# A change to a kernel

A Trainium2 kernel in raw Bass. Each change is traced through the code before it is run; then its result is given, and at the end why.

## The inputs

From the reference program:

~~~python
kernel_name = 'mk_audio_tower_d1_tok_audfeat512_r4_ddf76b'
~~~

The reference program's inputs, by name, type and shape:

~~~text
x: float32 [128, 750, 64]
L0_tok_w_off: float32 [32, 64, 16]
L0_tok_b_off: float32 [32]
L0_tok_w_def: float32 [128, 64, 16]
L0_tok_b_def: float32 [128]
L0_tok_cls_token: float32 [1, 1, 128]
L0_attn_Wq: float32 [128, 128]
L0_attn_Wk: float32 [128, 128]
L0_attn_Wv: float32 [128, 128]
L0_attn_W1: float32 [16, 256]
L0_attn_b1: float32 [16]
L0_attn_W2: float32 [1, 16]
L0_attn_b2: float32 [1]
L0_ffn_gate_w: float32 [8, 128]
L0_ffn_w1: float32 [8, 128, 128]
L0_ffn_b1: float32 [8, 128]
L0_ffn_w2: float32 [8, 128, 128]
L0_ffn_b2: float32 [8, 128]
L0_ffn_sw1: float32 [128, 128]
L0_ffn_sb1: float32 [128]
L0_ffn_sw2: float32 [128, 128]
L0_ffn_sb2: float32 [128]
~~~

## The kernel

This version passes the check below. Parts that the changes do not touch are left out, as marked.

~~~python
import concourse.bass as bass
from concourse import mybir
from contextlib import ExitStack
B, L, C = 128, 750, 64
K = 16
W = L // K
D = 128
S = W + 1
NB = 8
GB = 6
UNITS = B // NB
LP = 768
WP = LP // K
NG = 4
BP = NB // 2
GP = GB // 2
WG = WP // 16
NBLK = BP * WG
GBLK = GP * WG
XCOLS = 32 * NBLK
GCOLS = 32 * GBLK
TOK = GCOLS + 2 * W
COLS = NB * S
KP = K // 2
CH = LP // 128
HW = W * NG
H = 16
E = 8
RT = 94
RN = COLS // RT
OBLK = -(-COLS // 32)
OLAST = COLS - 32 * (OBLK - 1)
QG = 6
# ... lines 34 to 42 stand in the diff
    ("w1e", [128, 9 * 128]), ("w2e", [128, 9 * 128]), ("fb1", [128, 9]), ("sel", [72, E * 128]), ("b2col", [128, 1]),
    ("b2rep", [72, 128]), ("b2mask", [72, 3]), ("sb2", [128, 1]),
]
NFIRST = 6
AHEAD = {"m": 0, "e": 0, "r": -1, "f": -2, "g": -2, "d": -2, "c": 1, "b": 1, "n": 1, "h": 2, "k": 1, "a": 3, "p": 3, "q": 3,
         "y": 3, "t": 4, "x": 4}
# ... lines 49 to 55 stand in the diff
END_ORDER = {}
def wait(eng, sem, n):
    if isinstance(n, int) and n <= 0:
        return
    eng.wait_ge(sem, n)
class Chain:
    def __init__(self, eng, sem):
        self.eng, self.sem, self.base, self.n = eng, sem, 0, 0
    def __call__(self, ins):
        ins.then_inc(self.sem, 1)
        self.n += 1
        self.eng.wait_ge(self.sem, self.base + self.n)
    def mark(self):
        self.at = self.n
    def loop(self, i, first, per):
        self.outer = self.base + self.n
        self.base, self.n = self.outer + (i - first) * per, 0
    def end(self, trips, per):
        assert self.n == per, (self.n, per)
        self.base, self.n = self.outer + trips * per, 0
def audio_tower(nc, x, consts, rows, pw, est, out):
    fp32, bf16, i32 = mybir.dt.float32, mybir.dt.bfloat16, mybir.dt.int32
    ALU, ACT, AX = mybir.AluOpType, mybir.ActivationFunctionType, mybir.AxisListType
    ctx = ExitStack()
    with ctx:
        def sb(name, shape, dt=fp32):
            return ctx.enter_context(nc.sbuf_tensor(name, shape, dt))
        def sem(name):
            return ctx.enter_context(nc.semaphore(name))
        TH = sb("TH", [128, S, S])
        THf = TH[:, :, :].rearrange("p k q -> p (k q)")
        staged = {"sel": THf[0:72, 0:E * 128], "b2rep": THf[0:72, E * 128:E * 128 + 128]}
        b2r = THf[0:72, E * 128 + 128:E * 128 + 256]
        cs = {name: staged[name] if name in staged else sb("c_" + name, shape) for name, shape in CONSTS}
        ident, center = cs["ident"], cs["center"]
        wof = cs["wof"][:, :].rearrange("p (k o) -> p k o", o=32)
        wdef = cs["wdef"][:, :].rearrange("p (k d) -> p k d", d=D)
        w1e = cs["w1e"][:, :].rearrange("p (e f) -> p e f", f=128)
        w2e = cs["w2e"][:, :].rearrange("p (e f) -> p e f", f=128)
        base = cs["base"][:, :].rearrange("p (t n) -> p t n", n=4)
        identb = sb("identb", [128, 128], bf16)
        selb = sb("selb", [72, E, 128], bf16)
# ... lines 98 to 100 left out
        mean1 = sb("mean1", [128, 1])
        tables = sb("tables", [128, 1])
        scoreB = sb("scoreB", [128, 128])
        w1pad = sb("w1pad", [128, 2, 2, 32])
        w2blk = sb("w2blk", [128, 32])
        pe_b = sb("pe_b", [128, S])
        cls_pe = sb("cls_pe", [128, 1])
        xt = sb("xt", [128, NBLK, 4 * C])
# ... lines 109 to 122 stand in the diff
        PXB = [sb(f"PXB{p}", [128, NG * WP * 8]) for p in range(2)]
        WYB = [sb(f"WYB{p}", [128, WP * 8]) for p in range(2)]
        XN = [sb(f"XN{p}", [128, 2, CH * C]) for p in range(2)]
        HT = [sb(f"HT{p}", [128, CH // 2, NG, HW]) for p in range(2)]
        h0 = [sb(f"h0{p}", [128, NB, S]) for p in range(2)]
        SQHC = sb("SQHC", [128, 2 * COLS])
        SQ = [SQHC[:, 0:COLS], sb("SQ1", [128, COLS])[:, :]]
        HC = [SQHC[:, COLS:2 * COLS], sb("HC1", [128, COLS])[:, :]]
# ... lines 131 to 133 left out
        var = sb("var", [RT, RN])
        nt_ = sb("nt_", [RT, RN])
        ry = sb("ry", [RT, RN])
        ishift = sb("ishift", [RT, RN], i32)
        diag = [sb(f"diag{i}", [RT, RN, RT]) for i in range(2)]
# ... lines 139 to 141 left out
        SC = sb("SC", [S, NB, 64])
        smx = sb("smx", [S, NB])
        ssum = sb("ssum", [S, NB])
        sinv = sb("sinv", [S, NB])
        PT = sb("PT", [128, NB // 2, 2 * S])
        h1 = [sb(f"h1{p}", [128, COLS]) for p in range(2)]
        lg = sb("lg", [RT, RN, E])
        eg = sb("eg", [RT, RN, E])
        gmx = sb("gmx", [RT, RN])
        gp = sb("gp", [RT, RN, E])
        gsum = sb("gsum", [RT, RN])
# ... lines 153 to 159 stand in the diff
        cres = sb("cres", [RT, RN, E])
        cT = sb("cT", [72, COLS], bf16)
        HS = sb("HS", [128, 32 * OBLK])
        HE = [sb(f"HE{i}", [128, COLS]) for i in range(4)]
        GE = [sb(f"GE{i}", [128, COLS]) for i in range(4)]
        h2 = HS
        OUTS = [sb(f"OUTS{p}", [128, OBLK, 32]) for p in range(2)]
        bank = [ctx.enter_context(nc.psum_tensor(f"bank{i}", [128, 512], fp32)) for i in range(8)]
        bank3b = bank[3][:, :].bitcast(bf16)
        prod = bank[1][:, 0:WG * 2 * C].rearrange("p (k c) -> p k c", c=C)
        awp = bank[1][:, 384:384 + GBLK * 8].rearrange("p (k s) -> p k s", s=2)
        HCB, LNB = (6, 5), (7, 5)
        def cols(t):
            return bank[t][:, 0:COLS]
        const_in, zeroed, psum_zeroed, setup_psum, setup_mats, dve_consts = (
            sem(n) for n in ("const_in", "zeroed", "psum_zeroed", "setup_psum", "setup_mats", "dve_consts"))
        blk_in, lneg_in = sem("blk_in"), sem("lneg_in")
        ident_in, first_in = sem("ident_in"), sem("first_in")
        est_full, est_ready, est_out, est_in = sem("est_full"), sem("est_ready"), sem("est_out"), sem("est_in")
        x_in = [sem(f"x_in{j}") for j in range(BP)]
# ... lines 180 to 187 stand in the diff
        hc_full, sq_ready, hc_ready, var_full, diag_ready, rstd_full, z_ready = (
            [sem(f"{n}{i}") for i in range(2)] for n in ("hc_full", "sq_ready", "hc_ready", "var_full", "diag_ready", "rstd_full", "z_ready"))
        hqk_full, y_full, y_ready, v_full, v_ready, add_ready, th_ready = (
            sem(n) for n in ("hqk_full", "y_full", "y_ready", "v_full", "v_ready", "add_ready", "th_ready"))
        s_full, sc_ready, exp_ready, p_ready, pt_full, pt_ready, av_full, h1_ready = (
            sem(n) for n in ("s_full", "sc_ready", "exp_ready", "p_ready", "pt_full",
                             "pt_ready", "av_full", "h1_ready"))
        gl_full, lg_ready, gexp_ready, c_ready, ct_full, ct_ready = (
            sem(n) for n in ("gl_full", "lg_ready", "gexp_ready", "c_ready", "ct_full", "ct_ready"))
        up_full, he_ready, cb_full, ge_ready, down_done, yacc_full, h2_ready, outs_ready = (
            sem(n) for n in ("up_full", "he_ready", "cb_full", "ge_ready", "down_done", "yacc_full", "h2_ready",
                             "outs_ready"))
        passed = sem("passed")
        dve_chain, act_chain = sem("dve_chain"), sem("act_chain")
# ... lines 202 to 206 left out
        def steps(eng, engine, pieces, chain=None, last=(UNITS - 4) // 2):
            def step(i, t):
                for name in (END_ORDER.get(t, ORDER) if isinstance(i, int) else ORDER)[engine]:
                    v = t + AHEAD[name[0]]
                    if not isinstance(i, int):
# ... lines 212 to 232 left out
        def _(sp):
            def load_x(m, h):
                u = 2 * m + h
                for bp in range(BP):
                    if not (isinstance(m, int) and u == 0):
                        sp.wait_ge(x_turned, 4 * (u - 1) + bp + 1)
                    src = x[bass.ds(NB * u + 2 * bp, 2), :].rearrange(
                        "b (t w g n) -> g w b t n", t=WG, w=16, g=NG)
                    for g in range(NG):
                        sp.dma_start(xt[32 * g:32 * g + 32, WG * bp:WG * bp + WG, :], src[g]).then_inc(x_in[bp], 16)
            def next_x(m, h):
                if not (isinstance(m, int) and 2 * m + h < 1):
                    load_x(m, h)
# ... lines 246 to 252 stand in the diff
            def spread_positions(m, h):
                u = 2 * m + h
                sp.wait_ge(pw_out, 6 * 16 * (u + 1))
                sp.dma_start(PXB[h][:, :], pw[bass.ds(u, 1), 1].broadcast_to([128, NG * WP * 8])).then_inc(px_in[h], 16)
                wy = pw[bass.ds(u, 1), 0].rearrange("a (g n) -> g a n", g=NG)
                for g in range(NG):
                    sp.dma_start(WYB[h][32 * g:32 * g + 32, :], wy[g].broadcast_to([32, WP * 8])).then_inc(wy_in[h], 16)
            def load_rows(m, h):
                u = 2 * m + h
                if not (isinstance(m, int) and m == 0):
# ... lines 263 to 265 left out
            def write_estimate(a):
                def piece(m, h):
                    u = 2 * m + h
                    sp.wait_ge(est_ready, 2 * u + a + 1)
                    dst = est[bass.ds(u, 1), a].rearrange("u g p k -> p (u g) k")
                    sp.dma_start(dst, EST[:, a, :].rearrange("p (g k) -> p g k", k=S)).then_inc(est_out, 16)
                return piece
            def read_estimate(m, h):
# ... lines 274 to 276 left out
                sp.dma_start(SC[:, :, 0:S], src[0:S, 0:COLS].rearrange("q (b k) -> q b k", k=S)).then_inc(est_in, 16)
            def store(m, h):
                u = 2 * m + h
                sp.wait_ge(outs_ready, u + 1)
                dst = out[bass.ds(COLS * u, 32 * (OBLK - 1)), :].rearrange("(k i) (g j) -> g i k j", i=32, g=4)
                end = out[bass.ds(COLS * u + 32 * (OBLK - 1), OLAST), :].rearrange("i (g j) -> g i j", g=4)
                for g in range(4):
                    sp.dma_start(dst[g], OUTS[h][32 * g:32 * g + 32, 0:OBLK - 1, :]).then_inc(out_done[h], 16)
                    sp.dma_start(end[g], OUTS[h][32 * g:32 * g + OLAST, OBLK - 1, :]).then_inc(out_done[h], 16)
            load_x(0, 0)
            for name, _s in CONSTS[NFIRST:NFIRST + 1]:
                sp.dma_start(cs[name][:, :], consts[name]).then_inc(lneg_in, 16)
# ... lines 289 to 291 left out
            for name, _s in CONSTS[NFIRST + 1:]:
                sp.dma_start(cs[name][:, :], consts[name]).then_inc(const_in, 16)
# ... lines 294 to 301 left out
        def _(pool):
# ... lines 303 to 306 left out
            pool.memset(SC[:, :, :], 0.0).then_inc(zeroed, 1)
# ... lines 308 to 310 left out
            def gathers(m, h):
                u = 2 * m + h
                pool.wait_ge(idx_ready, u + 1)
                for bp in range(GP):
                    if not (isinstance(m, int) and m == 0):
# ... lines 316 to 327 left out
                gathers(i, 1)
        @block.scalar
        def _(act):
            chain = Chain(act, act_chain)
            act.dma_start(ident[:, :], consts["ident"]).then_inc(ident_in, 16)
            for name, _s in CONSTS[1:NFIRST]:
                act.dma_start(cs[name][:, :], consts[name]).then_inc(first_in, 16)
            def offsets_out(m, h):
# ... lines 336 to 342 stand in the diff
                    if b == 0 and half == 0:
                        act.wait_ge(px_in[h], 16 * (m + 1))
                    wait(act, dense_full, 4 * u + 2 * b + half - 1)
                    for c in range(CH // 2):
                        act.activation(HT[half][:, c, :, :].rearrange("p g (w n) -> p g w n", n=4),
                                       PXB[h][:, :].rearrange("p (g w i n) -> p i g w n", g=NG, i=2, n=4)[:, b, :, 0:W, :],
                                       ACT.Abs, bias=cs["lneg"][:, 3 * half + c:3 * half + c + 1]).then_inc(abs_ready, 1)
                def values(m, h):
                    act.wait_ge(abs_ready, 3 * (4 * (2 * m + h) + 2 * b + half + 1))
                    rows_ = HT[half][:, :, :, :].rearrange("p c g n -> p (c g n)")
                    act.activation(rows_, rows_, ACT.Relu, bias=1.0, scale=-1.0).then_inc(hat_ready, 1)
                return distances, values
            def squares(ln):
                def piece(m, h):
                    act.wait_ge(hc_full[ln], 2 * m + h + 1)
                    act.activation(SQ[ln], cols(HCB[ln]), ACT.Square).then_inc(sq_ready[ln], 1)
                    act.activation(HC[ln], cols(HCB[ln]), ACT.Copy).then_inc(hc_ready[ln], 1)
                return piece
            def value_rows(m, h):
                u = 2 * m + h
                act.wait_ge(v_full, u + 1)
                wait(act, av_full, u)
                act.activation(V[:, :, :], bank[7][:, :].rearrange("p (b n) -> p b n", n=128), ACT.Copy).then_inc(v_ready, 1)
# ... lines 366 to 369 left out
            def m3(m, h):
                u = 2 * m + h
                act.wait_ge(y_full, u + 1)
                act.activation(Y[:, :, :].rearrange("p b s -> p (b s)"), cols(7), ACT.Copy).then_inc(y_ready, 1)
            def m4(m, h):
                u = 2 * m + h
                hidden_tanh(u, 0)
            def m5(m, h):
                hidden_tanh(2 * m + h, 1)
            def estimates(a):
                def piece(m, h):
                    act.wait_ge(est_full, 2 * (2 * m + h) + a + 1)
                    act.activation(EST[:, a, :], bank[7][:, 0:QG * S], ACT.Copy).then_inc(est_ready, 1)
                return piece
            def m6(m, h):
                act.wait_ge(sc_ready, 2 * m + h + 1)
                for b in range(NB):
                    ins = act.activation(SC[:, b, 0:S], SC[:, b, 0:S], ACT.Exp, bias=smx[:, b:b + 1],
                                         accum_out=ssum[:, b:b + 1])
                ins.then_inc(exp_ready, 1)
            def m7(m, h):
                act.wait_ge(pt_full, 2 * m + h + 1)
                for i in range(2):
                    ins = act.activation(PT[64 * i:64 * i + 64, :, S * i:S * i + S],
                                         bank[5][64 * i:64 * i + 64, 0:NB // 2 * S].rearrange("p (b s) -> p b s", s=S), ACT.Copy)
                ins.then_inc(pt_ready, 1)
# ... lines 396 to 398 left out
            def gc(m, h):
                u = 2 * m + h
                act.wait_ge(ct_full, u + 1)
                act.activation(cT[:, :], bank3b[0:72, 0:COLS], ACT.Copy).then_inc(ct_ready, 1)
            def shared_hidden(m, h):
                u = 2 * m + h
                act.wait_ge(up_full, 9 * u + 1)
                wait(act, outs_ready, u)
                act.activation(HS[:, 0:COLS], cols(2), ACT.Relu, bias=cs["fb1"][:, E:E + 1]).then_inc(he_ready, 1)
            def hidden(e):
                def piece(m, h):
                    u = 2 * m + h
                    act.wait_ge(up_full, 9 * u + e + 2)
                    wait(act, ge_ready, 8 * u + e - 3)
                    act.activation(HE[e % 4][:, :], cols(2), ACT.Relu, bias=cs["fb1"][:, e:e + 1]).then_inc(he_ready, 1)
                return piece
            act.wait_ge(zeroed, 8)
            act.activation(tables[:, :], mean1[:, :], ACT.Copy)
            act.wait_ge(psum_zeroed, 1)
# ... lines 418 to 424 stand in the diff
            early("scalar", pieces, -2)
            act.wait_ge(psum_zeroed, 8)
            act.wait_ge(setup_psum, 3)
            act.activation(scoreB[:, :], bank[5][:, 0:128], ACT.Copy, scale=float(D) ** -0.5).then_inc(setup_mats, 1)
            act.wait_ge(zeroed, 8)
            for qk in range(2):
                for par in range(2):
                    act.activation(w1pad[:, qk, par, H * par:H * par + H], bank[6 + qk][:, 0:H], ACT.Copy).then_inc(setup_mats, 1)
            steps(act, "scalar", pieces)
        @block.vector
        def _(dve):
            chain = Chain(dve, dve_chain)
            for b in range(8):
                dve.memset(bank[b][:, :], 0.0).then_inc(psum_zeroed, 1)
# ... lines 439 to 441 left out
            chain(dve.tensor_copy(rowb[:, :], cs["rowbase"][:, :]))
            dve.wait_ge(psum_zeroed, 8)
            def turn_x(bp):
                def piece(m, h):
                    u = 2 * m + h
                    dve.wait_ge(x_in[bp], 16 * NG * (u + 1))
                    if bp == 0:
                        wait(dve, off_full, u)
                    dve.transpose(XT[:, :, 96 * bp:96 * bp + 96].rearrange("p q (t i) -> p t q i", i=32),
                                  xt[:, WG * bp:WG * bp + WG, :].rearrange("p t (q i) -> p t q i", i=32)).then_inc(x_turned, 1)
                return piece
# ... lines 453 to 479 stand in the diff
                    chain(dve.tensor_scalar(var[:, :], bank[LNB[ln]][0:RT, COLS:COLS + RN], EPS, None, ALU.add))
                    chain(dve.tensor_scalar(ishift[:, :], var[:, :].bitcast(i32), 1, None, ALU.logical_shift_right))
                    chain(dve.tensor_scalar(ry[:, :].bitcast(i32), ishift[:, :], -1.0, float(0x5F1FFFF9), ALU.mult, ALU.add))
                    chain(dve.scalar_tensor_tensor(nt_[:, :], ry[:, :], -0.703952253, ry[:, :], ALU.mult, ALU.mult))
                    chain(dve.tensor_tensor(nt_[:, :], nt_[:, :], var[:, :], ALU.mult))
                    chain(dve.scalar_tensor_tensor(ry[:, :], nt_[:, :], 1.68191391, ry[:, :], ALU.add, ALU.mult))
                    chain(dve.tensor_tensor(nt_[:, :], ry[:, :], ry[:, :], ALU.mult))
                    chain(dve.tensor_tensor(nt_[:, :], nt_[:, :], var[:, :], ALU.mult))
                    chain(dve.scalar_tensor_tensor(nt_[:, :], nt_[:, :], -10.0 / 3.0, nt_[:, :], ALU.add, ALU.mult))
                    chain(dve.scalar_tensor_tensor(ry[:, :], nt_[:, :], 5.0, ry[:, :], ALU.add, ALU.mult))
                    dve.tensor_tensor(diag[ln][:, :, :], ident[0:RT, 0:RT].unsqueeze(1).broadcast_to([RT, RN, RT]),
                                      ry[:, :].unsqueeze(2).broadcast_to([RT, RN, RT]), ALU.mult).then_inc(diag_ready[ln], 1)
                return piece
            def normalize(ln):
                def piece(m, h):
                    dve.wait_ge(rstd_full[ln], 2 * m + h + 1)
                    dve.wait_ge(hc_ready[ln], 2 * m + h + 1)
                    if ln:
                        dve.tensor_tensor(Z2[h][:, :], HC[1], cols(5), ALU.mult).then_inc(z_ready[1], 1)
                    else:
                        dve.tensor_tensor(Z[:, :, 0:S], HC[0].rearrange("p (b s) -> p b s", b=NB),
                                          cols(7).rearrange("p (b s) -> p b s", b=NB), ALU.mult).then_inc(z_ready[0], 1)
                return piece
            def combine(bp):
# ... lines 504 to 510 stand in the diff
                    def weight(s, a, b):
                        return awp[:, k0 + a:k0 + b, s:s + 1].broadcast_to([128, b - a, C])
                    first = G[h][:, k0:k0 + 2 * n, 0:C]
                    chain(dve.tensor_tensor(first, first, weight(0, 0, 2 * n), ALU.mult))
                    for part in range(2):
                        a, b = n * part, n * part + n
                        ins = dve.tensor_tensor(prod, G[h][:, k0 + a:k0 + b, C:2 * C], weight(1, a, b), ALU.mult)
                        if part == 0:
                            chain(ins)
                        else:
                            ins.then_inc(g_free, 1)
                            dve.wait_ge(g_free, GP * u + bp + 1)
                        chain(dve.tensor_tensor(VAL[:, a:b, :], G[h][:, k0 + a:k0 + b, 0:C], prod, ALU.add))
                    if bp == 0:
                        wait(dve, tok_full, u)
                    dve.transpose(VT[:, :, 96 * bp:96 * bp + 96].rearrange("p q (t i) -> p t q i", i=32),
                                  VAL[:, :, :].rearrange("p (t n) (c i) -> p t (n c) i", t=WG, i=32)).then_inc(vt_ready, 1)
                return piece
            def dense_out(b):
                def piece(m, h):
                    u = 2 * m + h
                    dve.wait_ge(dense_full, 4 * u + 2 * b + 2)
                    dve.wait_ge(wy_in[h], 16 * NG * (m + 1))
                    wait(dve, tok_full, u)
                    dst = VT[:, :, GCOLS + W * b:GCOLS + W * b + W].rearrange("p (n c) w -> p c n w", c=2)
# ... lines 536 to 542 stand in the diff
                dve.wait_ge(tok_full, 2 * m + h + 1)
                got = bank[0][:, 0:GCOLS].rearrange("p (a w i) -> p a i w", a=GP, i=2)
                dst = h0[h][:, 0:GB, 1:S].rearrange("p (a i) w -> p a i w", i=2)
                for a in range(GP):
                    dve.tensor_tensor(dst[:, a], got[:, a, :, 0:W], pe_b[:, 1:S].unsqueeze(1).broadcast_to([128, 2, W]), ALU.add)
                dve.tensor_tensor(h0[h][:, GB:NB, 1:S], bank[0][:, GCOLS:TOK].rearrange("p (b w) -> p b w", b=2),
                                  pe_b[:, 1:S].unsqueeze(1).broadcast_to([128, 2, W]), ALU.add).then_inc(h0_ready, 1)
            def m3(m, h):
                dve.wait_ge(hqk_full, 2 * m + h + 1)
                chain(dve.tensor_scalar(hq[:, :], bank[6][:, 0:S], cs["b1h"][:, 0:1], None, ALU.add))
                pair_sums(0)
            def pair_sums(half):
                q0, q1 = (0, QH) if half == 0 else (QH, S)
                dve.tensor_tensor(TH[:, q0:q1, :], hq[:, q0:q1].unsqueeze(2).broadcast_to([128, q1 - q0, S]),
                                  bank[6][:, S:2 * S].unsqueeze(1).broadcast_to([128, q1 - q0, S]), ALU.add).then_inc(add_ready, 1)
            def m4(m, h):
                pair_sums(1)
            def m6(m, h):
                dve.wait_ge(s_full, 2 * m + h + 1)
# ... lines 562 to 569 stand in the diff
                dve.tensor_tensor(SC[:, :, 0:S], SC[:, :, 0:S], sinv[:, :].unsqueeze(2).broadcast_to([S, NB, S]),
                                  ALU.mult).then_inc(p_ready, 1)
            def m8(m, h):
                dve.wait_ge(av_full, 2 * m + h + 1)
                dve.tensor_tensor(h1[h][:, :], cols(5), h0[h][:, :, :].rearrange("p b s -> p (b s)"), ALU.add).then_inc(h1_ready, 1)
            def m12(m, h):
                u = 2 * m + h
                dve.wait_ge(gl_full, u + 1)
                glv = bank[5][0:RT, 0:RN * E].rearrange("p (t e) -> p t e", e=E)
                chain(dve.reduce_max(gmx[:, :], glv, AX.X))
                dve.tensor_tensor(lg[:, :, :], glv, gmx[:, :].unsqueeze(2).broadcast_to([RT, RN, E]),
                                  ALU.subtract).then_inc(lg_ready, 1)
            def m13(m, h):
                other = lg[:, :, :].unsqueeze(2).broadcast_to([RT, RN, E, E])
                own = lg[:, :, :].unsqueeze(3).broadcast_to([RT, RN, E, E])
# ... lines 585 to 594 stand in the diff
                chain(dve.scalar_tensor_tensor(gp[:, :, :], rank[:, :, :], 2.0, eg[:, :, :], ALU.is_lt, ALU.mult))
                chain(dve.reduce_sum(gall[:, :], eg[:, :, :], AX.X))
                chain(dve.reduce_sum(gsum[:, :], gp[:, :, :], AX.X))
                chain(dve.scalar_tensor_tensor(gsum[:, :], gall[:, :], 1e-20, gsum[:, :], ALU.mult, ALU.add))
                chain(dve.reciprocal(ginv[:, :], gsum[:, :]))
                chain(dve.tensor_tensor(cw[:, :, :], gp[:, :, :], ginv[:, :].unsqueeze(2).broadcast_to([RT, RN, E]), ALU.mult))
                wait(dve, ct_full, 2 * m + h)
                def thrice(t):
                    return t[:, :, :].unsqueeze(2).broadcast_to([RT, RN, 3, E])
                chain(dve.tensor_copy(c3[:, :, 0, :, :], thrice(cw)))
                chain(dve.tensor_tensor(cres[:, :, :], cw[:, :, :], c3[:, :, 0, 0, :], ALU.subtract))
                chain(dve.tensor_copy(c3[:, :, 1, :, :], thrice(cres)))
                dve.tensor_tensor(c3[:, :, 2, :, :], thrice(cres), c3[:, :, 1, :, :], ALU.subtract).then_inc(c_ready, 1)
            def weighted(e):
                def piece(m, h):
# ... lines 610 to 612 left out
                    wait(dve, down_done, 9 * u + e - (2 if e >= 4 else 3))
                    dve.tensor_tensor(GE[e % 4][:, :], HE[e % 4][:, :], cols(3), ALU.mult).then_inc(ge_ready, 1)
                return piece
            def d8(m, h):
                dve.wait_ge(yacc_full, 2 * m + h + 1)
                dve.scalar_tensor_tensor(h2[:, 0:COLS], cols(4), cs["sb2"][:, 0:1], h1[h][:, :], ALU.add, ALU.add).then_inc(h2_ready, 1)
            def d9(m, h):
                u = 2 * m + h
                dve.wait_ge(h2_ready, u + 1)
                if not (isinstance(m, int) and m == 0):
                    dve.wait_ge(out_done[h], 8 * 16 * m)
                dve.transpose(OUTS[h][:, :, :].rearrange("p k j -> p (k j)"), h2[:, :]).then_inc(outs_ready, 1)
            pieces = {"m1": rstd(0), "m2": normalize(0), "m3": m3, "m4": m4, "r6": m6, "r7": m7, "r8": m8, "r10": rstd(1),
                      "r11": normalize(1), "r12": m12, "r13": m13, "r14": m14, "d8": d8, "d9": d9, "b3": b3, "a4": stage_a}
# ... lines 627 to 629 left out
            pieces.update({f"g{e}": weighted(e) for e in range(E)})
# ... lines 631 to 634 left out
            dve.tensor_copy(selb[:, :, :].rearrange("p e n -> p (e n)"), cs["sel"][:, :]).then_inc(dve_consts, 1)
            dve.tensor_scalar(pe_b[:, :], cs["peT"][:, :], cs["bdef"][:, 0:1], None, ALU.add).then_inc(dve_consts, 1)
            dve.tensor_tensor(cls_pe[:, :], cs["cls"][:, :], cs["peT"][:, 0:1], ALU.add).then_inc(dve_consts, 1)
            chain(dve.tensor_copy(b2t[0][:, :], cs["b2rep"][:, :]))
            chain(dve.tensor_tensor(b2r, cs["b2rep"][:, :], b2t[0][:, :], ALU.subtract))
            chain(dve.tensor_copy(b2t[1][:, :], b2r))
            chain(dve.tensor_tensor(b2t[2][:, :], b2r, b2t[1][:, :], ALU.subtract))
            chain(dve.tensor_scalar(b2r, b2t[0][:, :], cs["b2mask"][:, 0:1], None, ALU.mult))
            for i in range(1, 3):
                ins = dve.scalar_tensor_tensor(b2r if i == 1 else b2s[:, :], b2t[i][:, :], cs["b2mask"][:, i:i + 1], b2r,
                                               ALU.mult, ALU.add)
                if i == 1:
# ... lines 647 to 652 stand in the diff
            steps(dve, "vector", pieces, chain, last=(UNITS - 6) // 2)
        @block.tensor
        def _(pe):
            def b3(m, h):
                u = 2 * m + h
                pe.wait_ge(vt_ready, GP * (u + 1))
                pe.wait_ge(dense_read, 2 * (u + 1))
                for q in range(KP):
                    mm = pe.matmul(bank[0][:, 0:TOK], wdef[:, q, :], VT[:, q, :], start=(q == 0), stop=(q == KP - 1))
                mm.then_inc(tok_full, 1)
            def a3(m, h):
                u = 2 * m + h
                if isinstance(m, int) and u < 2:
                    wait(pe, ot_read, u)
                else:
                    pe.wait_ge(h0_ready, u - 1)
                pe.wait_ge(x_turned, 4 * (u + 1))
                for r in range(2):
                    for g in range(4):
                        q = 4 * r + g
                        mm = pe.matmul(bank[0][32 * g:32 * g + 32, 0:XCOLS], wof[:, q, :], XT[:, q, :],
                                       start=(r == 0), stop=(r == 1), skip_group_check=True)
                mm.then_inc(off_full, 1)
            def a4(m, h):
                pe.wait_ge(off_ready, 2 * m + h + 1)
                pe.matmul(bank[0][:, 0:XCOLS], cs["selm"][:, :], off4[:, :], start=True, stop=True).then_inc(ot_full, 1)
            def dense(b, half):
                def piece(m, h):
                    u = 2 * m + h
                    if half == 0:
                        if b == 1:
                            pe.wait_ge(dense_read, 2 * u + 1)
                        elif isinstance(m, int) and u >= UNITS - 1:
                            pe.wait_ge(h0_ready, u)
                        else:
                            pe.wait_ge(ot_read, u + 2)
                        pe.wait_ge(xn_in[h], 16 * (m + 1))
                    pe.wait_ge(hat_ready, 4 * u + 2 * b + half + 1)
                    for c in range(2):
                        for k in range(CH // 2):
                            ch = CH // 2 * half + k
                            for g in range(NG):
                                mm = pe.matmul(bank[0][32 * g:32 * g + 32, HW * c:HW * c + HW],
# ... lines 696 to 699 left out
            def centered(ln):
                def piece(m, h):
                    u = 2 * m + h
                    if ln:
                        pe.wait_ge(h1_ready, u + 1)
                        src = h1[h][:, :]
                    else:
                        wait(pe, sc_ready, u)
                        pe.wait_ge(h0_ready, u + 1)
                        src = h0[h][:, :, :].rearrange("p b s -> p (b s)")
                    pe.matmul(cols(HCB[ln]), center[:, :], src, start=True, stop=True).then_inc(hc_full[ln], 1)
                return piece
            def variance(ln):
                def piece(m, h):
# ... lines 714 to 716 left out
                    else:
                        wait(pe, est_ready, 2 * u)
                    pe.wait_ge(sq_ready[ln], u + 1)
                    for t in range(RN):
                        mm = pe.matmul(bank[LNB[ln]][0:RT, COLS + t:COLS + t + 1], SQ[ln][:, RT * t:RT * t + RT], mean1[:, :],
# ... lines 722 to 724 left out
            def spread_rstd(ln):
                def piece(m, h):
                    pe.wait_ge(diag_ready[ln], 2 * m + h + 1)
                    pe.matmul(cols(LNB[ln]), spread[0:RT, :], diag[ln][:, :, :].rearrange("p t r -> p (t r)"),
                              start=True, stop=True).then_inc(rstd_full[ln], 1)
                return piece
            def values(m, h):
                pe.wait_ge(y_ready, 2 * m + h + 1)
                for b in range(NB // 2):
                    mm = pe.matmul(bank[7][:, 128 * b:128 * b + 128], Z[:, 2 * b:2 * b + 2, :].rearrange("p b s -> p (b s)"),
                                   cs["wvT"][:, :], start=True, stop=True)
                mm.then_inc(v_full, 1)
            def m3(m, h):
                u = 2 * m + h
                pe.wait_ge(z_ready[0], u + 1)
                for qk in range(2):
                    for par in range(2):
                        for g in range(4):
                            mm = pe.matmul(bank[6][32 * g:32 * g + 32, qk * S:qk * S + S], w1pad[:, qk, par, :],
# ... lines 744 to 746 left out
            def m5(m, h):
                u = 2 * m + h
                pe.wait_ge(add_ready, 2 * u + 2)
                for b in range(NB):
                    mm = pe.matmul(bank[6][0:S, S * b:S * b + S], Y[:, b, :], Z[:, b, 0:S], start=True, stop=True)
                mm.then_inc(s_full, 1)
            def estimate(a):
                def piece(m, h):
# ... lines 755 to 760 left out
                    for j in range(4):
                        q0, q1 = QH * a + j, min(QH * a + QH, S)
                        n = len(range(q0, q1, 4))
                        mm = pe.matmul(bank[7][32 * j:32 * j + 32, 0:n * S], w2blk[:, :], TH[:, q0:q1:4, :],
# ... lines 765 to 767 left out
            def m7(m, h):
                pe.wait_ge(p_ready, 2 * m + h + 1)
                wait(pe, lg_ready, 2 * m + h)
                pe.sem_inc(passed, 1)
                for b in range(NB // 2):
                    mm = pe.transpose(bank[5][:, S * b:S * b + S], SC[:, 2 * b:2 * b + 2, :].rearrange("p b s -> p (b s)"),
                                      ident[0:S, 0:S])
                mm.then_inc(pt_full, 1)
            def m8(m, h):
                pe.wait_ge(pt_ready, 2 * m + h + 1)
                for b in range(NB // 2):
                    mm = pe.matmul(bank[5][:, 2 * S * b:2 * S * b + 2 * S], V[:, b, :], PT[:, b, :], start=True, stop=True)
                mm.then_inc(av_full, 1)
            def m12(m, h):
                u = 2 * m + h
                pe.wait_ge(z_ready[1], u + 1)
                for t in range(RN):
                    mm = pe.matmul(bank[5][0:RT, E * t:E * t + E], Z2[h][:, RT * t:RT * t + RT], cs["gwT"][:, :],
                                   start=True, stop=True)
                mm.then_inc(gl_full, 1)
            def gc(m, h):
                u = 2 * m + h
                pe.wait_ge(c_ready, u + 1)
                wait(pe, ge_ready, 8 * u)
                for t in range(RN):
                    mm = pe.transpose(bank3b[0:72, RT * t:RT * t + RT], c3[:, t, :, :, :].rearrange("p a b e -> p (a b e)"),
                                      identb[0:RT, 0:RT])
                mm.then_inc(ct_full, 1)
            def up(e):
                def piece(m, h):
                    u = 2 * m + h
                    if e == E:
                        wait(pe, he_ready, 9 * u)
# ... lines 801 to 813 left out
            def down(e):
                def piece(m, h):
                    u = 2 * m + h
                    if e == E:
                        pe.wait_ge(he_ready, 9 * u + 1)
                        wait(pe, h2_ready, u)
                    else:
                        pe.wait_ge(ge_ready, 8 * u + e + 1)
                    pe.matmul(cols(4), w2e[:, e, :], HS[:, 0:COLS] if e == E else GE[e % 4][:, :],
                              start=(e == E), stop=False).then_inc(down_done, 1)
# ... lines 824 to 826 left out
            pieces = {"m0": centered(0), "m1": variance(0), "m2": spread_rstd(0), "m3": m3, "m4": values, "m5": m5,
                      "m51": estimate(0), "m52": estimate(1), "r7": m7, "r8": m8, "r9": centered(1), "r10": variance(1),
                      "r11": spread_rstd(1), "r12": m12,
                      "gc": gc, "fs": up(E), "ds": down(E), "d8": d8, "b3": b3, "a3": a3, "a4": a4}
            pieces.update({f"n{2 * b + half}": dense(b, half) for b in range(2) for half in range(2)})
            pieces.update({f"f{e}": up(e) for e in range(E)})
            pieces.update({f"g{e}": spread_weights(e) for e in range(E)})
            pieces.update({f"d{e}": down(e) for e in range(E)})
# ... lines 835 to 844 left out
            pe.matmul(bank[5][:, 0:128], cs["wq"][:, :], cs["wk"][:, :], start=True, stop=True).then_inc(setup_psum, 1)
            pe.matmul(bank[6][:, 0:H], cs["wq"][:, :], cs["w1qT"][:, :], start=True, stop=True).then_inc(setup_psum, 1)
            pe.matmul(bank[7][:, 0:H], cs["wk"][:, :], cs["w1kT"][:, :], start=True, stop=True).then_inc(setup_psum, 1)
            pe.wait_ge(setup_mats, 5)
            steps(pe, "tensor", pieces)
def kernel(**inputs):
    import numpy as np
    import concourse.bacc as bacc
    from concourse.bass_utils import run_bass_kernel_spmd
    f = np.float32
    a = {n: np.asarray(v) for n, v in inputs.items()}
    p = np.arange(128)
    def taps(w):
        o = w.shape[0]
        return w.reshape(o, 2, 32, NG, 4).transpose(3, 2, 4, 1, 0).reshape(128, KP * o)
    pos = np.arange(S, dtype=f)[:, None]
    div = np.exp(np.arange(0, D, 2, dtype=f) * f(-np.log(10000.0) / D))
    pe = np.zeros((S, D), f)
    pe[:, 0::2] = np.sin(pos * div)
    pe[:, 1::2] = np.cos(pos * div)
    g, i = p // 32, p % 32
    dydx = np.r_[np.arange(0, 32, 2), np.arange(1, 32, 2)]
    boff = a["L0_tok_b_off"][dydx]
# ... lines 868 to 874 stand in the diff
        for r in range(8):
            selm[:, r // 4, 4 * gg + r % 4, gg, r] = 1
    sel = np.zeros((3, 3, E, E, 128), f)
    for e in range(E):
        sel[:, 0, e, e] = 1
    xp = np.zeros((B, LP, C), f)
    xp[:, 0:L] = a["x"]
# ... lines 882 to 888 stand in the diff
        "w1qT": W1[:, :D].T, "w1kT": W1[:, D:].T, "b1h": np.tile(a["L0_attn_b1"], NB)[:, None],
        "gwT": a["L0_ffn_gate_w"].T, "tri": np.broadcast_to(np.tril(np.ones((E, E), f), -1).reshape(1, 64), (128, 64)),
        "w1e": np.concatenate([a["L0_ffn_w1"], a["L0_ffn_sw1"][None]]).transpose(1, 0, 2).reshape(128, 9 * 128),
        "w2e": np.concatenate([a["L0_ffn_w2"], a["L0_ffn_sw2"][None]]).transpose(1, 0, 2).reshape(128, 9 * 128),
        "fb1": np.concatenate([a["L0_ffn_b1"], a["L0_ffn_sb1"][None]]).T, "sel": sel.reshape(72, E * 128),
        "b2col": np.broadcast_to(a["L0_attn_b2"], (128, 1)), "b2rep": np.tile(a["L0_ffn_b2"], (9, 1)),
        "b2mask": np.repeat(np.tile(np.eye(3, dtype=f), (3, 1)), E, 0), "sb2": a["L0_ffn_sb2"][:, None],
        "w2col": a["L0_attn_W2"].T, "x": xp.reshape(B, LP * C),
# ... lines 897 to 899 left out
    for name, v in host.items():
        v = np.ascontiguousarray(v)
# ... lines 902 to 904 left out
    pw = nc.dram_tensor("pw", (UNITS, 2, NG * WP * 8), mybir.dt.float32, kind="Internal").ap()
    est = nc.dram_tensor("est", (UNITS, 2, QG, 128, S), mybir.dt.float32, kind="Internal").ap()
    audio_tower(nc, aps["x"], aps, aps, pw, est, out)
    r = run_bass_kernel_spmd(nc, [arrays], core_ids=[0])
    return r.results[0]["out_0"].reshape(B, S, D)
~~~

## The check

Each version is built for the chip and then run in the instruction-level simulator with its race detector on. The run must end, and the outputs must be finite and agree with the reference within bounds. A version can fail by a data race, a semaphore race, a deadlock, NaN or inf, wrong values, a read of memory that it has not written, or a refusal by the build. The simulator fills memory that was never written with NaN and refuses most reads of bytes that still belong to an earlier tile.

## Change 1, to the kernel above

~~~diff
--- before.py
+++ after.py
@@ -34,9 +34,10 @@
 QH = 4 * QG
 EPS = 1e-5
 ROUND = 8388608.0
+TINY = 2.0 ** -126
 CONSTS = [
     ("ident", [128, 128]), ("wof", [128, KP * 32]), ("selm", [128, 128]), ("base", [128, NBLK * 4]),
-    ("boff", [128, 8]), ("rowbase", [128, GBLK]),
+    ("boff", [128, 1]), ("rowbase", [128, GBLK]),
     ("lneg", [128, CH]), ("wdef", [128, KP * D]), ("bdef", [128, 1]), ("cls", [128, 1]),
     ("peT", [128, S]), ("center", [128, 128]), ("wq", [128, 128]), ("wk", [128, 128]), ("wvT", [128, 128]),
     ("w1qT", [128, H]), ("w1kT", [128, H]), ("b1h", [128, 1]), ("gwT", [128, E]), ("tri", [128, E * E]),
@@ -49,7 +50,7 @@
 ORDER = {
     "tensor": ("gc n0 fs g0 n1 m0 f0 ds f1 m1 r7 f2 g1 r8 d0 m2 g2 r9 m3 f3 g3 m4 r10 m5 f4 g4 m51 d1 r11 f5 n2 g5 m52 n3 "
                "r12 d2 f6 g6 d3 b3 f7 g7 a3 d4 a4 d5 d6 d7 d8").split(),
-    "scalar": ("gc k0 fs r6 f0 m0 f1 r7 k1 f2 k2 m3 r9 f3 m41 m4 m5 f4 m51 k3 f5 h0 m52 h1 r12 h2 f6 h3 f7 a3").split(),
+    "scalar": ("gc k0 fs r6 f0 m0 f1 r7 k1 f2 k2 m3 r9 f3 m41 m4 m5 f4 m51 k3 f5 h0 m52 h1 r12 h2 f6 h3 f7 a3 a4").split(),
     "vector": ("r6 c0 r7 g0 m1 g1 r8 m2 n0 g2 m3 m4 g3 r10 g4 c1 r11 g5 c2 n1 r12 r13 g6 r14 b3 g7 t0 t1 a4 d8 t2 d9 t3").split(),
     "sync": ("x0 e0 e1 e2 p0 q0 y0 d9").split(),
 }
@@ -109,14 +110,13 @@
         XT = sb("XT", [128, KP, XCOLS])
         off4 = sb("off4", [128, XCOLS])
         offT = sb("offT", [128, NBLK, 32])
-        offs = sb("offs", [128, NBLK, 8])
-        nw = sb("nw", [128, NBLK, 4])
+        px = sb("px", [128, NBLK, 4])
+        nw = [sb(f"nw{p}", [128, NBLK, 4]) for p in range(2)]
+        rest = sb("rest", [128, GBLK, 4])
         rr = sb("rr", [128, GBLK, 4])
-        e01 = sb("e01", [128, GBLK, 4, 2])
-        e01f = e01[:, :, :, :].rearrange("p t n s -> p (t n s)")
+        e01 = [sb(f"e01{p}", [128, GBLK, 4, 2]) for p in range(2)]
         rowb = sb("rowb", [128, GBLK])
         idx = [sb(f"idx{p}", [128, GBLK * 4], i32) for p in range(2)]
-        aw = [sb(f"aw{p}", [128, GBLK, 4, 2]) for p in range(2)]
         G = [sb(f"G{p}", [128, GBLK * 4, 2 * C]) for p in range(2)]
         VAL = sb("VAL", [128, WG * 4, C])
         VT = sb("VT", [128, KP, GCOLS + 2 * W])
@@ -153,7 +153,7 @@
         gall = sb("gall", [RT, RN])
         ginv = sb("ginv", [RT, RN])
         gt = sb("gt", [RT, RN, E, E])
-        eq = sb("eq", [RT, RN, E, E])
+        least = sb("least", [RT, E * E])
         rank = sb("rank", [RT, RN, E])
         cw = sb("cw", [RT, RN, E])
         c3 = sb("c3", [RT, RN, 3, 3, E], bf16)
@@ -180,8 +180,9 @@
         gathered = [[sem(f"gathered{p}{j}") for j in range(GP)] for p in range(2)]
         xn_in, px_in, wy_in, out_done = ([sem(f"{n}{p}") for p in range(2)] for n in ("xn_in", "px_in", "wy_in", "out_done"))
         pw_out = sem("pw_out")
-        x_turned, off_full, off_ready, ot_full, ot_read, idx_ready, pw_ready = (
-            sem(n) for n in ("x_turned", "off_full", "off_ready", "ot_full", "ot_read", "idx_ready", "pw_ready"))
+        x_turned, off_full, off_ready, ot_full, ot_read, idx_ready, pw_ready, rest_ready, e_ready = (
+            sem(n) for n in ("x_turned", "off_full", "off_ready", "ot_full", "ot_read", "idx_ready", "pw_ready", "rest_ready", "e_ready"))
+        nw_abs, e_abs = sem("nw_abs"), sem("e_abs")
         g_free, vt_ready, tok_full, h0_ready = (sem(n) for n in ("g_free", "vt_ready", "tok_full", "h0_ready"))
         abs_ready, hat_ready, dense_full, dense_read = (
             sem(n) for n in ("abs_ready", "hat_ready", "dense_full", "dense_read"))
@@ -246,7 +247,7 @@
             def write_positions(m, h):
                 u = 2 * m + h
                 sp.wait_ge(pw_ready, u + 1)
-                for r, t in ((0, nw[:, GBLK:NBLK, :]), (1, offs[:, GBLK:NBLK, 4:8])):
+                for r, t in ((0, nw[h][:, GBLK:NBLK, :]), (1, px[:, GBLK:NBLK, :])):
                     dst = pw[bass.ds(u, 1), r].rearrange("a (g t i n) -> t (a g) i n", g=NG, t=WG, i=32)
                     for wg in range(WG):
                         sp.dma_start(dst[wg], t[:, wg, :]).then_inc(pw_out, 16)
@@ -336,7 +337,21 @@
                 u = 2 * m + h
                 wait(act, ot_full, u)
                 act.wait_ge(off_full, u + 1)
-                act.activation(off4[:, :], bank[0][:, 0:XCOLS], ACT.Copy).then_inc(off_ready, 1)
+                act.activation(off4[:, :], bank[0][:, 0:XCOLS], ACT.Identity, bias=cs["boff"][:, 0:1]).then_inc(off_ready, 1)
+            def row_hats(m, h):
+                u = 2 * m + h
+                act.wait_ge(ot_read, u + 1)
+                if not (isinstance(m, int) and u < 2):
+                    act.wait_ge(pw_out, 6 * 16 * (u - 1))
+                act.activation(nw[h][:, :, :], offT[:, :, 0:4], ACT.Abs).then_inc(nw_abs, 1)
+                act.wait_ge(nw_abs, u + 1)
+                act.activation(nw[h][:, :, :], nw[h][:, :, :], ACT.Relu, bias=1.0, scale=-1.0).then_inc(pw_ready, 1)
+                act.wait_ge(rest_ready, u + 1)
+                for i in range(2):
+                    act.activation(e01[h][:, :, :, i], rest[:, :, :], ACT.Abs, bias=float(i)).then_inc(e_abs, 1)
+                act.wait_ge(e_abs, 2 * u + 2)
+                e = e01[h][:, :, :, :].rearrange("p t n s -> p (t n s)")
+                act.activation(e, e, ACT.Relu, bias=1.0, scale=-1.0).then_inc(e_ready, 1)
             def hats(b, half):
                 def distances(m, h):
                     u = 2 * m + h
@@ -418,7 +433,7 @@
             act.wait_ge(lneg_in, 16)
             pieces = {"m0": squares(0), "m3": m3, "m41": value_rows, "m4": m4, "m5": m5, "m51": estimates(0), "m52": estimates(1),
                       "r6": m6, "r7": m7, "r9": squares(1), "r12": m12,
-                      "gc": gc, "fs": shared_hidden, "a3": offsets_out}
+                      "gc": gc, "fs": shared_hidden, "a3": offsets_out, "a4": row_hats}
             pieces.update({f"{'hk'[b]}{2 * half + i}": hats(b, half)[i] for b in range(2) for half in range(2) for i in range(2)})
             pieces.update({f"f{e}": hidden(e) for e in range(E)})
             early("scalar", pieces, -3)
@@ -453,27 +468,20 @@
             def stage_a(m, h):
                 u = 2 * m + h
                 dve.wait_ge(ot_full, u + 1)
+                wait(dve, nw_abs, u)
                 dve.transpose(offT[:, :, :].rearrange("p t r -> p (t r)"), bank[0][:, 0:XCOLS]).then_inc(ot_read, 1)
                 dve.wait_ge(ot_read, u + 1)
                 wait(dve, pw_out, 6 * 16 * u)
-                chain(dve.tensor_tensor(offs[:, :, :], offT[:, :, 0:8], cs["boff"][:, :].unsqueeze(1).broadcast_to([128, NBLK, 8]), ALU.add))
-                chain(dve.tensor_tensor(offs[:, :, 4:8], offs[:, :, 4:8], base, ALU.add))
-                pxg = offs[:, 0:GBLK, 4:8]
+                chain(dve.tensor_tensor(px[:, :, :], offT[:, :, 4:8], base, ALU.add))
+                pxg = px[:, 0:GBLK, :]
                 chain(dve.tensor_scalar(rr[:, :, :], pxg, -0.5, 0.0, ALU.add, ALU.max))
                 chain(dve.tensor_scalar(rr[:, :, :], rr[:, :, :], float(L - 2), ROUND, ALU.min, ALU.add))
                 dve.tensor_tensor(idx[h][:, :].rearrange("p (t n) -> p t n", n=4), rr[:, :, :],
                                   rowb[:, :].unsqueeze(2).broadcast_to([128, GBLK, 4]), ALU.add).then_inc(idx_ready, 1)
+                wait(dve, e_abs, 2 * u)
+                dve.scalar_tensor_tensor(rest[:, :, :], rr[:, :, :], ROUND, pxg, ALU.subtract, ALU.subtract).then_inc(rest_ready, 1)
                 dve.wait_ge(idx_ready, u + 1)
-                chain(dve.scalar_tensor_tensor(nw[:, :, :], offs[:, :, 0:4], -1.0, offs[:, :, 0:4], ALU.mult, ALU.max))
-                dve.tensor_scalar(nw[:, :, :], nw[:, :, :], 1.0, 1.0, ALU.min, ALU.subtract).then_inc(pw_ready, 1)
-                dve.wait_ge(pw_ready, u + 1)
-                chain(dve.scalar_tensor_tensor(e01[:, :, :, 0], rr[:, :, :], ROUND, pxg, ALU.subtract, ALU.subtract))
-                chain(dve.tensor_scalar(e01[:, :, :, 1], e01[:, :, :, 0], 1.0, None, ALU.add))
-                chain(dve.scalar_tensor_tensor(e01f, e01f, -1.0, e01f, ALU.mult, ALU.max))
                 chain(dve.tensor_scalar(rowb[:, :], rowb[:, :], float(NB * LP), None, ALU.add))
-                chain(dve.tensor_scalar(e01f, e01f, 1.0, 1.0, ALU.min, ALU.subtract))
-                chain(dve.tensor_tensor(aw[h][:, :, :, :], e01[:, :, :, :],
-                                        nw[:, 0:GBLK, :].unsqueeze(3).broadcast_to([128, GBLK, 4, 2]), ALU.mult))
             def rstd(ln):
                 def piece(m, h):
                     dve.wait_ge(var_full[ln], 2 * m + h + 1)
@@ -504,7 +512,9 @@
                 def piece(m, h):
                     u = 2 * m + h
                     if bp == 0:
-                        chain(dve.tensor_copy(awp, aw[h][:, :, :, :].rearrange("p t n s -> p (t n) s")))
+                        dve.wait_ge(e_ready, u + 1)
+                        chain(dve.tensor_tensor(awp.rearrange("p (t n) s -> p t n s", n=4), e01[h][:, :, :, :],
+                                                nw[h][:, 0:GBLK, :].unsqueeze(3).broadcast_to([128, GBLK, 4, 2]), ALU.mult))
                     dve.wait_ge(gathered[h][bp], 16 * 4 * WG * (m + 1))
                     k0 = 4 * WG * bp
                     n = 2 * WG
@@ -536,7 +546,7 @@
                     got = bank[0][:, 0:2 * HW].rearrange("p (c w n) -> p c n w", c=2, n=4)
                     wy = WYB[h][:, :].rearrange("p (w i n) -> p i n w", i=2, n=4)[:, b, :, 0:W]
                     for c in range(2):
-                        ins = dve.scalar_tensor_tensor(dst[:, c], got[:, c], -1.0, wy, ALU.mult, ALU.mult)
+                        ins = dve.tensor_tensor(dst[:, c], got[:, c], wy, ALU.mult)
                     ins.then_inc(dense_read, 1)
                 return piece
             def b3(m, h):
@@ -562,8 +572,7 @@
                 sc = bank[6][0:S, 0:COLS].rearrange("p (b s) -> p b s", b=NB)
                 dve.wait_ge(est_in, 16 * (2 * m + h + 1))
                 chain(dve.scalar_tensor_tensor(SC[:, :, 0:S], sc, cs["b2col"][0:S, 0:1], SC[:, :, 0:S], ALU.add, ALU.add))
-                chain(dve.reduce_max(smx[:, :], SC[:, :, 0:S], AX.X))
-                dve.tensor_scalar(smx[:, :], smx[:, :], -1.0, None, ALU.mult).then_inc(sc_ready, 1)
+                dve.tensor_reduce(smx[:, :], SC[:, :, 0:S], AX.X, ALU.max, negate=True).then_inc(sc_ready, 1)
             def m7(m, h):
                 dve.wait_ge(exp_ready, 2 * m + h + 1)
                 chain(dve.reciprocal(sinv[:, :], ssum[:, :]))
@@ -585,10 +594,7 @@
                 dve.wait_ge(lg_ready, 2 * m + h + 1)
                 chain(dve.tensor_tensor(gt[:, :, :, :], other, own, ALU.subtract))
                 gtv = gt[:, :, :, :].rearrange("p t i j -> p t (i j)")
-                eqv = eq[:, :, :, :].rearrange("p t i j -> p t (i j)")
-                chain(dve.scalar_tensor_tensor(eqv, gtv, 0.0, cs["tri"][0:RT, :].unsqueeze(1).broadcast_to([RT, RN, E * E]),
-                                               ALU.is_equal, ALU.mult))
-                chain(dve.scalar_tensor_tensor(gtv, gtv, 0.0, eqv, ALU.is_gt, ALU.add))
+                chain(dve.tensor_tensor(gtv, gtv, least[:, :].unsqueeze(1).broadcast_to([RT, RN, E * E]), ALU.is_ge))
                 chain(dve.reduce_sum(rank[:, :, :], gt[:, :, :, :], AX.X))
             def m14(m, h):
                 dve.wait_ge(gexp_ready, 2 * m + h + 1)
@@ -647,6 +653,7 @@
                     chain(ins)
             ins.then_inc(dve_consts, 1)
             dve.wait_ge(dve_consts, 5)
+            chain(dve.tensor_scalar(least[:, :], cs["tri"][0:RT, :], -TINY, TINY, ALU.mult, ALU.add))
             for p in range(2):
                 chain(dve.tensor_copy(h0[p][:, :, 0:1], cls_pe[:, :].unsqueeze(1).broadcast_to([128, NB, 1])))
             dve.wait_ge(zeroed, 8)
@@ -868,7 +875,7 @@
     tap = 4 * g[:, None] + np.arange(4)[None, :]
     word = (np.arange(NBLK) % WG)[None, :] * 16 + (i // 2)[:, None]
     base = (word[:, :, None] * K + tap[:, None, :]).astype(f)
-    boff8 = np.stack([boff[tap], boff[K + tap]], 1).reshape(128, 8)
+    boff1 = np.concatenate([boff, np.zeros(96, f)])[:, None]
     rowbase = ((np.arange(GBLK) // WG * 2)[None, :] + (i % 2)[:, None]) * LP - ROUND
     selm = np.zeros((4, 2, K, NG, 32), f)
     for gg in range(NG):
@@ -882,7 +889,7 @@
     W1 = a["L0_attn_W1"]
     host = {
         "ident": np.eye(128, dtype=f), "wof": taps(a["L0_tok_w_off"][dydx]), "selm": selm.reshape(128, 128),
-        "base": base.reshape(128, NBLK * 4), "boff": boff8, "rowbase": rowbase.astype(f),
+        "base": base.reshape(128, NBLK * 4), "boff": boff1, "rowbase": rowbase.astype(f),
         "lneg": -(CH * p[:, None] + np.arange(CH)[None, :]).astype(f), "wdef": taps(a["L0_tok_w_def"]),
         "bdef": a["L0_tok_b_def"][:, None], "cls": a["L0_tok_cls_token"].reshape(128, 1), "peT": pe.T,
         "center": (np.eye(128) - 1.0 / D).astype(f), "wq": a["L0_attn_Wq"], "wk": a["L0_attn_Wk"], "wvT": a["L0_attn_Wv"].T,
~~~

### Trace

1. The diff, hunk by hunk.
 - Constants: `TINY` is added, and `boff` shrinks to `[128, 1]`.
 - `ORDER`: "scalar" gains `a4`.
 - Buffers: `offs` is replaced by single `px`; `nw` and `e01` become pairs; `rest` is new; `aw` is gone; `eq` gives way to `least`.
 - Semaphores: `rest_ready`, `e_ready`, `nw_abs` and `e_abs` are new.
 - SP: `write_positions` reads `nw[h]` and `px`.
 - ACT: `offsets_out` adds the bias, and the new `row_hats` now increments `pw_ready`.
 - DVE: `stage_a` is cut down; `combine` forms `awp` from `e01[h]` and `nw[h]`; `dense_out` drops the sign; `m6` uses a negated max; `m13` compares with `least`, which is set up once.
 - Host: `boff1` replaces `boff8`.

2. Does the bias still reach the right rows? `selm` is `(4, 2, K, NG, 32)`, set for every first index, so the second matmul adds four 32-row groups. `boff1` holds `boff` in rows 0–31 and zeros in the other 96, so the bias is added once. Row `K * (r // 4) + 4 * gg + r % 4` gives `boff[tap]` and `boff[K + tap]`, as `boff8` did. The values agree.

3. Who brings `boff` in before ACT reads it? ACT's own queue loads it with `first_in`. The printed ACT start waits `zeroed`, `psum_zeroed` and `lneg_in`, not `first_in`. `offsets_out` does wait `off_full`, which PE raises after a matmul with `wof`, a member of the same five DMAs. PE's setup wait for `wof` is in left-out lines, so this order cannot be closed from the print. No finding is based on it.

4. Signs. The old weights were `min(|x|,1) - 1` on both factors, so the product was positive. The new `Relu(1 - |x|)` factors give the same product. For the dense path the old `nw` was negative and was undone by `-1.0`; now `nw` is positive and `tensor_tensor(dst, got, wy, mult)` has no sign. `e01[..., i] = |rest + i|` equals the old pair. Consistent.

5. Rank. `least` is `TINY - TINY * tri`: 0 where `tri` is 1, 2^-126 elsewhere. `gt >= 0` counts ties where `tri` is set, and `gt >= TINY` is a strict greater otherwise, short of subnormal differences. `least` is chained before `steps`. `smx` with `negate=True` gives the old negated maximum, which ACT uses as bias after `sc_ready`. Both stand.

6. `offT`: DVE's transpose for unit u overwrites what ACT's Abs of u−1 reads. `wait(dve, nw_abs, u)` comes directly before the transpose, and `nw_abs` is u once units 0 to u−1 are done. For u = 0 the wait is skipped. DVE's read into `px` is chained. Ordered.

7. `nw[h]` reuse. For u = 2 ACT waits `pw_out` at 96, which is unit 0's six DMAs of 16. Can unit 1's DMAs make up the count? `spread_positions` on SP waits `96 * (u + 1)` before the next write in order `p0 q0`, so unit 0 is complete first. The other reader is `combine` of u−2: at step t, `c0` handles t+1 and `a4` handles t+3, and `c0` precedes `a4` in the vector list. The `awp` operation is chained, hence finished before DVE raises `ot_read` for u, which ACT waits on. Closed by `act.wait_ge(ot_read, u + 1)`.

8. `rest` and `e01[h]`. DVE waits `e_abs` at 2u before overwriting `rest`; two increments per unit make that exact. ACT waits `rest_ready` at u+1 to read it, and `e_abs` at 2u+2 before the in-place Relu. `combine` waits `e_ready` at u+1. `e_ready` comes from an instruction later on ACT than the `nw` Relu; ACT is a strict FIFO by the Trainium skill's queue-depth account. `e01[h]` for u is written only after `rest_ready`, itself after `combine` of u−2. No fault appears there.

9. `px` is single, written by DVE and read by two parties. Write against the earlier read: `wait(dve, pw_out, 6 * 16 * u)` precedes the `px` write, so unit u−1's DMA reads are over. That direction holds. Now the read after the write: which line makes SP wait for `px`?
 SP: `sp.wait_ge(pw_ready, u + 1)`, then `(1, px[:, GBLK:NBLK, :])` is sent out.
 `pw_ready` is now raised only by ACT's `nw[h]` Relu. What precedes that Relu on ACT is `ot_read >= u + 1`, for u ≥ 2 `pw_out >= 96 * (u - 1)`, and `nw_abs >= u + 1`. 
 On DVE, `ot_read` is raised by the transpose; only after it come `dve.wait_ge(ot_read, u + 1)`, the `pw_out` wait, and `chain(dve.tensor_tensor(px[:, :, :], offT[:, :, 4:8], base, ALU.add))`.
 So from `ot_read` two branches fork: DVE to `px`, ACT to `pw_ready`. ACT's wait on `rest_ready`, which would come after `px`, stands after the `pw_ready` increment.

10. Take u = 0. `ot_read` = 1. ACT runs Abs, `nw_abs` = 1, Relu, `pw_ready` = 1. DVE runs the `px` add, counted only on `dve_chain`. SP passes at `pw_ready` = 1 and starts three DMAs of `nw` and then three of `px`. Nothing makes any of those wait on `dve_chain`, `idx_ready` or `rest_ready`. A middle unit, u = 7: the same fork, with DVE holding also for `pw_out` 672. The last, u = 15, has the same shape.

11. Could another SP wait stand between them? The SP list is `x0 e0 e1 e2 p0 q0 y0 d9`. `load_x` waits `x_turned`, and `write_estimate` waits `est_ready`; these come from work of other units that is before `a4` in DVE's order, so they do not cover the unit's `px` write. `spread_positions` comes after the write. The old code closed it because `pw_ready` was raised by DVE's own `nw` operation, later than the chained `offs` adds; the removed line took that ordering with it. In time the two ACT instructions and the DMA start would usually leave `px` finished, so the values may be right, but the order is only luck of timing.

12. Remaining places. A deadlock: `e_ready` for unit t+1 is produced by ACT's `a4` two steps earlier, and `rest_ready` for u comes from DVE without waiting for ACT's `a4` of u, only for u−1. There is no cycle. New operands: ACT reads and writes SBUF there, and `awp` in PSUM is fp32, written by DVE from SBUF inputs. Legal by the Trainium skill's PSUM access table.

13. Weighing. Values, ranks, signs and buffer pairs hold as far as printed. The one fault is the unordered DVE write of `px` against SP's DMA read of it, present in every unit on every schedule. The race detector is expected to report it at the first unit, before any value is compared.

Verdict before the run: it fails with a data race (chance of passing: 5 in 100).

### Result

The version failed with a data race.

~~~text
RaceCondition: Single-core race (core 0)
READ(px) without proper synchronization with prior op WRITE(px) which is DVE instruction #18, but this READ is only synchronized with DVE instructions through #17. The current op is SDMA packets on HWDGE queue of SP (qSPDynamicHW) engines 0,1,2,3 (#36 on engine 0).
Prior Instruction I-2797 : DVE TensorTensor wait:S[ot_read]>=1 out=[dt.float32@px_set:[[48, 128], [1, 48]]] in=[dt.float32@offT_set+4:[[384, 128], [32, 12], [1, 4]], dt.float32@c_base_set:[[48, 128], [1, 48]]] op=AluOpType.add  update:S[dve_chain]++1
Current Instruction I-93 :  SP DMACopy out=[dt.float32@pw_set+1536:[[384, 4], [4, 32], [1, 4]]] in=[dt.float32@px_set+36:[[48, 128], [1, 1], [1, 4]]] queue=qSPDynamicHW mode=Copy oob_is_err=True cce_op=AluOpType.bypass single_packet=False ant_dge_precooked=False  update:S[pw_out]+=16
~~~

## Why change 1 failed

Another version passed the same check. Against the failing version:

~~~diff
--- before.py
+++ after.py
@@ -247,7 +247,7 @@
             def write_positions(m, h):
                 u = 2 * m + h
                 sp.wait_ge(pw_ready, u + 1)
-                for r, t in ((0, nw[h][:, GBLK:NBLK, :]), (1, px[:, GBLK:NBLK, :])):
+                for r, t in ((1, px[:, GBLK:NBLK, :]), (0, nw[h][:, GBLK:NBLK, :])):
                     dst = pw[bass.ds(u, 1), r].rearrange("a (g t i n) -> t (a g) i n", g=NG, t=WG, i=32)
                     for wg in range(WG):
                         sp.dma_start(dst[wg], t[:, wg, :]).then_inc(pw_out, 16)
@@ -345,8 +345,8 @@
                     act.wait_ge(pw_out, 6 * 16 * (u - 1))
                 act.activation(nw[h][:, :, :], offT[:, :, 0:4], ACT.Abs).then_inc(nw_abs, 1)
                 act.wait_ge(nw_abs, u + 1)
+                act.wait_ge(rest_ready, u + 1)
                 act.activation(nw[h][:, :, :], nw[h][:, :, :], ACT.Relu, bias=1.0, scale=-1.0).then_inc(pw_ready, 1)
-                act.wait_ge(rest_ready, u + 1)
                 for i in range(2):
                     act.activation(e01[h][:, :, :, i], rest[:, :, :], ACT.Abs, bias=float(i)).then_inc(e_abs, 1)
                 act.wait_ge(e_abs, 2 * u + 2)
~~~

The message names the pair. The write is the `add` into `px` (I-2797, which waits `ot_read` at 1, hence unit 0). The read is SP's DMA I-93: `px_set+36` is GBLK·4 = 9·4, and `pw_set+1536` is row `r` = 1, so it is the first of the three `px` transfers.

SP's only guard is `sp.wait_ge(pw_ready, u + 1)`. The change moved that increment to ACT's Relu on `nw[h]`, which rests on `ot_read` and `nw_abs`. DVE raises `ot_read` at the transpose, likely instruction #17, before the `px` add, #18. SP is thus ordered through #17 only. In the earlier kernel DVE's own `nw` operation raised `pw_ready` after the chained `offs` additions, and that protected the read.

The repair moves `act.wait_ge(rest_ready, u + 1)` ahead of the Relu. DVE raises `rest_ready` by an operation that follows the chained `px` write, so `pw_ready` now implies a finished `px`: a cure. Swapping the DMA order adds no wait.

The deciding rule comes from the code: no wait joins the two accesses. The Trainium skill's architecture page calls unsynchronised access to one memory a real hazard, so a chip could send stale positions; how often is not run.

The trace in hindsight. Steps 9 and 10 decided it: the fork at `ot_read`, with `pw_ready` on one branch and `px` on the other, is what the message reports at unit 0. One detail of step 11 is off, if `x0` is `next_x`: by `AHEAD`, its `load_x` handles unit t+4 and so waits for `x_turned` of unit t+3, the same unit whose positions `p0` writes, not of another unit. DVE turns that unit one step earlier, before its `a4`, so the wait still does not cover `px` and the conclusion stands.

The result settles the doubt over `px`. Step 3 left `first_in` open because of left-out lines, and this message does not speak to it. Step 7 takes the pieces behind `p0` and `q0` from names whose table is not printed. Step 8 draws completion from ACT's FIFO queue; the passing version keeps that path, which settles nothing about a chip. Step 11's remark that `px` would "usually" be finished is a guess, not run. No second fault was named.

To carry over. When a semaphore's increment moves to another engine, list every buffer its waiters read, and check for each that the new increment follows that buffer's writer.
